# A change to a kernel

A Trainium2 kernel in raw Bass. Each change is traced through the code before it is run; then its result is given, and at the end why.

## The inputs

From the reference program:

~~~python
kernel_name = 'mk_sandwich_d1_jaxref_r4_64e541'
~~~

The reference program's inputs, by name, type and shape:

~~~text
L0_attn_x: float32 [2, 2048, 256]
L0_attn_Wq: float32 [256, 256]
L0_attn_Wk: float32 [256, 256]
L0_attn_Wv: float32 [256, 256]
L0_attn_Wo: float32 [256, 256]
L0_attn_q_norm_w: float32 [16]
L0_attn_k_norm_w: float32 [16]
L0_ffn_w1_w: float32 [1024, 256]
L0_ffn_w1_s: float32 [1024]
L0_ffn_w2_w: float32 [1024, 256]
L0_ffn_w2_s: float32 [1024]
L0_ffn_h1_w: float32 [1024, 1024]
L0_ffn_h1_s: float32 [1024]
L0_ffn_h2_w: float32 [1024, 1024]
L0_ffn_h2_s: float32 [1024]
L0_ffn_w3_w: float32 [256, 1024]
L0_ffn_w3_s: float32 [256]
~~~

## The kernel

This version passes the check below. Parts that the changes do not touch are left out, as marked.

~~~python
from contextlib import ExitStack
import numpy as np
import concourse.bass as bass
from concourse import mybir
F32 = mybir.dt.float32
F32R = mybir.dt.float32r
I32 = mybir.dt.int32
ALU = mybir.AluOpType
ACT = mybir.ActivationFunctionType
AX = mybir.AxisListType
P = 128
B, T, D = 2, 2048, 256
H, HD = 16, 16
HID = 1024
NT = B * T // P
TPB = T // P
DC = D // P
HC = HID // P
QH = 4
NU = B * H // QH
QW = 512
NQT = T // QW
KPQ = QW // P
PARTS = 4 * HD
ROWS = PARTS + 1
PAIRS = QH // 2
STRIP = 32
LN_EPS = 1e-5
RMS_EPS = 1e-6
MASKED = -1e30
TG = 4
NG = NT // TG
MAX_SCORE = 40.0
W_CHUNK = 2048
W_CHUNKS = (2 * D * HID + 2 * HID * HID + HID * D) // P // W_CHUNK
WSTEPS = 12
NPIECE = B * NQT
class Shared:
    pass
class Arena:
    def __init__(self, nc, start):
        self.nc, self.at = nc, start
    def __call__(self, name, shape, dt=F32):
        t = self.nc.alloc_sbuf_tensor_at(name, shape, dt, offset=self.at)
        self.at += -(-4 * int(np.prod(shape[1:])) // 32) * 32
        return t
def at(it, per, n):
    return it * per + n
def wait(eng, sem, value):
    if not isinstance(value, int) or value > 0:
        eng.wait_ge(sem, value)
def wait_apart(eng, passed, sem, value):
    eng.wait_ge(sem, value)
    eng.sem_inc(passed, 1)
class Chain:
    def __init__(self, eng, passed, sem, base=0):
        self.eng, self.passed, self.sem, self.base, self.n = eng, passed, sem, base, 0
    def add(self, ins):
        self.n += 1
        ins.then_inc(self.sem, 1)
    def join(self):
        wait_apart(self.eng, self.passed, self.sem, self.base + self.n)
    def __call__(self, ins):
        self.add(ins)
        self.join()
def ahead(it, j):
    return (it + j // TG, j % TG)
def peeled(eng, n, body):
    body(0, True, False)
    with eng.Fori(1, n - 1) as it:
        body(it, False, False)
    body(n - 1, False, True)
def score_banks():
    out = []
    for qt in reversed(range(NQT)):
        banks, k0 = [], KPQ * qt
        for h in range(QH):
            banks.append(([(k0, h, 0, 512, 0)], [0]))
        for h in range(QH):
            banks.append(([(k0 + 1, h, 128, 384, 0), (k0 + 3, h, 384, 128, 384)], [0, 384]))
        for h in range(2):
            banks.append(([(k0 + 2, h, 256, 256, 0), (k0 + 2, h + 2, 256, 256, 256)], [0, 256]))
        for kb in reversed(range(k0)):
            for h in range(QH):
                banks.append(([(kb, h, 0, 512, 0)], []))
        out.append((qt, banks))
    return out
def score_groups():
    groups = []
    for qt, banks in score_banks():
        cuts = [1] + [2] * ((len(banks) - 2) // 2) + [1]
        assert sum(cuts) == len(banks)
        at_ = 0
        for i, c in enumerate(cuts):
            groups.append((qt, banks[at_:at_ + c], i == len(cuts) - 1))
            at_ += c
    return groups
def in_turn(banks):
    out = []
    for k in range(2):
        for n, (items, _) in enumerate(banks):
            out += [(n, item) for item in items[k:k + 1]]
    return out
GROUPS = score_groups()
NGR = len(GROUPS)
NPB = 9
NSB = 3
LAG = 4
assert NGR % NPB == 0 and NGR % NSB == 0
HAS_TRI = [any(tri for _, tri in banks) for _, banks, _ in GROUPS]
NMASK = sum(HAS_TRI)
FIRST = {}
for _i, (_qt, _banks, _) in enumerate(GROUPS):
    for _items, _ in _banks:
        FIRST.setdefault(_items[0][0] // KPQ, _i)
LAST = {qt: i for i, (qt, _, ends) in enumerate(GROUPS) if ends}
def build(nc, x, wq, wk, wv, wo, qw, kw, cos, sin, wffn, w1s, w2s, h1s, h2s, w3s, out):
    def dram(name, shape):
        return nc.dram_tensor(name, shape, F32, kind="Internal").ap()
    qk_parts = dram("qk_parts", [2, 2, B, H * HD, T])
    v_all = dram("v_all", [NU, P, TPB, QH * STRIP])
    neg_max = dram("neg_max", [B * H, T])
    attn_t = dram("attn_t", [B, H * HD, T])
    with ExitStack() as top:
        g = Shared()
        g.ctx = top
        g.passed = top.enter_context(nc.semaphore("passed"))
        g.kq_in = [top.enter_context(nc.semaphore(f"kq_in{i}")) for i in range(NQT)]
        g.wo_in = top.enter_context(nc.semaphore("wo_in"))
        g.v_in = [top.enter_context(nc.semaphore(f"v_in{i}")) for i in range(NQT)]
        g.psum = top.enter_context(nc.psum_tensor("psum", [P, 8 * QW], F32))
        g.bank = [g.psum[:, i * QW:(i + 1) * QW] for i in range(8)]
        arena = Arena(nc, -(-nc.sbuf_base // 32) * 32)
        g.ident = arena("ident", [P, P])
        g.qk_small = arena("qk_small", [P, 1], I32)
        g.qk_small_f = arena("qk_small_f", [P, 1])
        g.fine = arena("fine", [P, 1], I32)
        g.w_diff = arena("w_diff", [P, W_CHUNKS * 4])
        g.ones = arena("ones", [P, 1])
        g.worst = arena("worst", [P, 1])
        g.warm = arena("warm", [P, 1])
        g.eps = arena("eps", [P, 3])
        weights_at = arena.at
        work_at = weights_at + W_CHUNKS * W_CHUNK * 4
        g.Wr = Arena(nc, weights_at)("Wr", [P, W_CHUNKS, W_CHUNK], F32R)
        g.Wf = Arena(nc, weights_at)("Wf", [P, W_CHUNKS, W_CHUNK])
        work = Arena(nc, work_at)
        g.QT = work("QT", [P, PAIRS, T], F32R)
        g.KT = work("KT", [P, PAIRS, T], F32R)
        g.V = work("V", [P, TPB, QH, STRIP])
        g.o_sb = [work(f"o_sb{i}", [P, QW]) for i in range(2)]
        g.den = work("den", [P, QW])
        g.o_norm = [work(f"o_norm{i}", [P, QW]) for i in range(2)]
        g.staged = work("staged", [P, W_CHUNK])
        g.probs = [work(f"probs{i}", [P, 2 * QW]) for i in range(NPB)]
        after = Arena(nc, work_at)
        g.Wo = after("Wo", [P, DC, D])
        g.S = after("S_scales", [P, 4, HC])
        g.S3 = after("S3", [P, D])
        g.at_in = after("at_in", [P, DC, QW])
        g.x_in = after("x_in", [P, TG, D])
        g.x2 = after("x2", [P, 2, TG, D])
        g.xf = after("xf", [P, TG, D])
        g.st = after("st", [P, 3, TG, 6])
        g.mv = after("mv_ffn", [P, 3, TG, 2])
        g.sd = after("sd", [P, 3, TG])
        g.rs = after("rs", [P, 3, TG])
        g.xs = after("xs", [P, 2, DC, QW], F32R)
        g.xfT = after("xfT", [P, DC, QW])
        first = prep(nc, g, Arena(nc, weights_at), work_at, Arena(nc, work.at), x, wq, wk, wv, qw, kw, cos, sin,
                     qk_parts, v_all)
        heads = attention(nc, g, x, wo, wffn, w1s, w2s, h1s, h2s, w3s, qk_parts, v_all, attn_t, first)
        with nc.Block() as block:
            @block.sync
            def _(sp):
                first.sync(sp)
                heads.load_chunk(sp, 0)
                heads.sync(sp)
            @block.gpsimd
            def _(pool):
                first.gpsimd(pool)
                heads.gpsimd(pool)
            @block.scalar
            def _(act):
                first.scalar(act)
                heads.scalar(act)
            @block.tensor
            def _(pe):
                first.tensor(pe)
                heads.tensor(pe)
            @block.vector
            def _(dve):
                first.vector(dve)
                heads.vector(dve)
        ffn(nc, g, after, Arena(nc, weights_at), wo, wffn, x, qk_parts, v_all, neg_max, attn_t, out)
def prep(nc, g, low, low_end, high, x, wq, wk, wv, qw, kw, cos, sin, qk_parts, v_all):
    ident, passed, bank = g.ident, g.passed, g.bank
    ctx = g.ctx
    def sem(name):
        return ctx.enter_context(nc.semaphore(name + "_p"))
    hi = low("hi", [P, 2, 4, 2 * P], F32R)
    lo = low("lo", [P, 2, 4, 2 * P], F32R)
    X = low("X", [P, NPIECE * TG, D])
    W = low("W", [P, DC, 3 * D])
    T1 = low("T1", [P, TPB, 2, HD])
    T2 = low("T2", [P, TPB, 2, HD])
    norm = low("norm", [P, NPIECE, 2, TG])
    xn = low("xn", [P, 2, D])
    xnT = low("xnT", [P, 2, DC, P])
    sq = low("sq", [P, 2, 2 * D])
    ra = low("ra", [P, 2, 2 * D])
    rb = low("rb", [P, 2, 2 * D])
    rc = low("rc", [P, 2, 2 * D])
    rd = low("rd", [P, 2, 2 * D])
    assert low.at <= low_end
    vst = high("vst", [P, 2, H // QH, 2, QH * STRIP])
    C = high("C", [P, TPB, HD // 2])
    S = high("S", [P, TPB, HD // 2])
# ... lines 219 to 262 left out
    NTILE = NPIECE * TG
    half = HD // 2
    def piece_of(it):
        return NQT - 1 - it % NQT
    def batch_of(it):
        return B - 1 - it // NQT
    xv = x.rearrange("(n j p) d -> n p j d", j=TG, p=P)
    def sync(sp):
        def load_x(it):
            sp.dma_start(X[:, it * TG:(it + 1) * TG, :], xv[batch_of(it) * NQT + piece_of(it)]).then_inc(x_in[it], 16)
# ... lines 273 to 295 left out
        def load(it):
            sp.wait_ge(parts_out[1], (it + 1) * 64)
            sp.wait_ge(v_out[1], (it + 1) * 16)
            load_pair_piece(sp, qk_parts, g.QT, g.KT, 0, piece_of(it), g.kq_in[piece_of(it)])
            load_v_piece(sp, v_all, g.V, 0, piece_of(it), g.v_in[piece_of(it)])
# ... lines 301 to 308 left out
    def gpsimd(pool):
# ... lines 310 to 317 left out
        for n in range(NTILE):
# ... lines 319 to 324 left out
            pool.tensor_tensor(rd[:, s, :].rearrange("p (g d) -> p g d", d=HD),
                               rc[:, s, :].rearrange("p (g d) -> p g d", d=HD),
                               ri[:, s, :].unsqueeze(2).to_broadcast([P, 2 * H, HD]),
                               ALU.mult).then_inc(rd_ready, 1)
    def put_hi(act, n):
        s, it, h = n % 2, n // TG, n % TG // 2
        act.wait_ge(tq_ready, n + 1)
        wait(act, parts_out[h], it * 64)
        nc.scalar.copy(hi[:, h, :, s * P:(s + 1) * P], p_tq[s]).then_inc(hi_ready, 1)
    def scalar(act):
        def group_std(n):
            act.wait_ge(var_ready, n + 1)
            nc.scalar.activation(g_std[:], g_mv[:, :, 1], ACT.Sqrt, bias=g.eps[:, 0:1]).then_inc(std_ready, 1)
        def put_xn(n):
            s, it, j = n % 2, n // TG, n % TG
            act.wait_ge(norm_ready, it + 1)
            wait(act, xt_ready, n - 1)
            nc.scalar.activation(xn[:, s, :], X[:, n, :], ACT.Identity, bias=norm[:, it, 1, j:j + 1],
                                 scale=norm[:, it, 0, j:j + 1]).then_inc(xn_ready, 1)
        def put_xnT(n):
            s = n % 2
            act.wait_ge(xt_ready, n + 1)
            wait(act, qkv_ready, n - 1)
            nc.scalar.copy(xnT[:, s], p_tp[s]).then_inc(xnT_ready, 1)
# ... lines 349 to 355 left out
        for n in range(NTILE):
# ... lines 357 to 369 left out
            nc.scalar.activation(rms[:, s, :], ms[:, s, :], ACT.Sqrt, bias=g.eps[:, 1:2],
                                 scale=1.0 / HD).then_inc(rms_ready, 1)
            if j == 2 and it < NPIECE - 2:
                group_std(it + 2)
            if n >= 2:
                put_hi(act, n - 2)
    def vector(dve):
        step = Chain(dve, passed, dve_step)
        def stats(n, i):
            nc.vector.bn_stats(g_stats[:, i, :], X[:, n * TG + i, :]).then_inc(stat_step, 1)
        def aggregate(n):
            wait_apart(dve, passed, stat_step, (2 * n + 1) * TG)
            for i in range(TG):
                nc.vector.bn_aggr(g_mv[:, i, :], g_stats[:, i, :]).then_inc(stat_step, 1)
            wait_apart(dve, passed, stat_step, (2 * n + 2) * TG)
            dve.nop().then_inc(var_ready, 1)
        def factors(n):
            dve.wait_ge(std_ready, n + 1)
            nc.vector.reciprocal(norm[:, n, 0], g_std[:]).then_inc(rstd_ready, 1)
            wait_apart(dve, passed, rstd_ready, n + 1)
            nc.vector.scalar_tensor_tensor(out=norm[:, n, 1], in0=g_mv[:, :, 0], scalar=-1.0, in1=norm[:, n, 0],
                                           op0=ALU.mult, op1=ALU.mult).then_inc(norm_ready, 1)
            wait_apart(dve, passed, norm_ready, n + 1)
        def all_stats(n):
            dve.wait_ge(x_in[n], 16)
            for i in range(TG):
                stats(n, i)
            aggregate(n)
# ... lines 398 to 417 left out
        def put_lo(n):
            s, it, h = n % 2, n // TG, n % TG // 2
            dve.wait_ge(hi_ready, n + 1)
            wait(dve, parts_out[h], it * 64)
            nc.vector.tensor_tensor(lo[:, h, :, s * P:(s + 1) * P], p_tq[s],
                                    hi[:, h, :, s * P:(s + 1) * P].bitcast(F32),
                                    ALU.subtract).then_inc(lo_ready, 1)
# ... lines 425 to 450 left out
    def turn_x(pe, n):
        s = n % 2
        pe.wait_ge(xn_ready, n + 1)
        wait(pe, xnT_ready, n - 1)
        for c in range(DC):
            ins = pe.transpose(p_tp[s][:, c, :], xn[:, s, c * P:(c + 1) * P], ident[:])
        ins.then_inc(xt_ready, 1)
    def turn_qk(pe, n):
        s = n % 2
        pe.wait_ge(rd_ready, n + 1)
        wait(pe, lo_ready, n - 1)
        for c in range(4):
            ins = pe.transpose(p_tq[s][:, c, :], rd[:, s, c * P:(c + 1) * P], ident[:])
        ins.then_inc(tq_ready, 1)
# ... lines 465 to 483 left out
    parts.sync, parts.gpsimd, parts.scalar, parts.vector, parts.tensor = sync, gpsimd, scalar, vector, tensor
    parts.turn_qk, parts.put_hi, parts.n = turn_qk, put_hi, NTILE
    parts.v_ready, parts.xnT_ready, parts.rb_ready, parts.sq_ready, parts.lo_ready = (
        v_ready, xnT_ready, rb_ready, sq_ready, lo_ready)
    return parts
def rotate(nc, qk, ra, rb, t1, t2):
    half = HD // 2
    qk4, ra4, rb4 = (t.rearrange("p (k h d) -> p k h d", k=2, d=HD) for t in (qk, ra, rb))
    nc.vector.tensor_tensor(ra4, qk4, t1.unsqueeze(2).to_broadcast([P, 2, H, HD]), ALU.mult)
    for a in range(2):
        ins = nc.vector.tensor_tensor(
            rb4[:, :, :, a * half:(a + 1) * half], qk4[:, :, :, (1 - a) * half:(2 - a) * half],
            t2[:, :, a * half:(a + 1) * half].unsqueeze(2).to_broadcast([P, 2, H, half]), ALU.mult)
    return ins
def load_v_piece(sp, v_all, V, u, piece, landed):
    keys = slice(piece * KPQ, (piece + 1) * KPQ)
    sp.dma_start(V[:, keys], v_all.rearrange("u p k (h e) -> u p k h e", e=STRIP)[u, :, keys]).then_inc(landed, 16)
def load_quad_piece(sp, qk_parts, QT, KT, u, piece, landed):
    b, quad = u // (H // QH), u % (H // QH)
    for side, rows in ((0, (0, 0, 1, 1)), (1, (0, 1, 0, 1))):
        for r, part in enumerate(rows):
            src = qk_parts[part, side, b].rearrange("(q h d) t -> q d h t", h=QH, d=HD)[
                quad, :, :, piece * QW:(piece + 1) * QW]
            dst = (QT, KT)[side][r * HD:(r + 1) * HD, :, piece * QW:(piece + 1) * QW].bitcast(F32)
            sp.dma_start(dst, src).then_inc(landed, 16)
def load_pair_piece(sp, qk_parts, QT, KT, u, piece, landed):
    b, quad = u // (H // QH), u % (H // QH)
    for side, rows in ((0, (0, 0, 1, 1)), (1, (0, 1, 0, 1))):
        for half in range(2):
            for r, part in enumerate(rows):
                src = qk_parts[part, side, b].rearrange("(q n f d) t -> q f d n t", n=PAIRS, f=2, d=HD)[
                    quad, half, :, :, piece * QW:(piece + 1) * QW]
                row = half * PARTS + r * HD
                dst = (QT, KT)[side][row:row + HD, :, piece * QW:(piece + 1) * QW].bitcast(F32)
                sp.dma_start(dst, src).then_inc(landed, 16)
def load_shift(sp, neg_max, QT, u, piece, landed):
    src = neg_max.rearrange("(u o h) t -> u o h t", h=QH, o=1)[u, :, :, piece * QW:(piece + 1) * QW]
    sp.dma_start(QT[4 * HD:ROWS, :, piece * QW:(piece + 1) * QW].bitcast(F32), src).then_inc(landed, 16)
def unbounded_attention(nc, g, s_, qk_parts, v_all, neg_max, attn_t):
    ident, passed, ctx = g.ident, g.passed, g.ctx
    def sem(name):
        return ctx.enter_context(nc.semaphore(name + "_u"))
    QS = s_("QS", [P, QH, T], F32R)
    KS = s_("KS", [P, QH, T], F32R)
    V = s_("V_u", [P, TPB, QH, STRIP])
# ... lines 529 to 558 left out
    NR = QH * TPB
    NLOAD = (8 * NQT + 1) * 16
    items = [(qt, kb, h, max(0, kb - KPQ * qt) * P) for qt in range(NQT)
             for kb in [*range(KPQ * qt, KPQ * (qt + 1)), *range(KPQ * qt)] for h in range(QH)]
    NI = len(items)
    cuts = [kb >= KPQ * qt for qt, kb, _, _ in items]
    NCUT = sum(cuts)
    ends = [max(n for n, item in enumerate(items) if item[0] == qt) for qt in range(NQT)]
    def unbounded(eng):
        return eng.If(eng.value_load(g.qk_small[0:1, 0:1], min_val=0, max_val=1) == 0)
# ... lines 569 to 614 left out
    def scalar(act):
        with unbounded(act):
            with act.Fori(0, NU) as u:
                for i, (qt, kb, h, q0) in enumerate(items):
                    act.wait_ge(score_ready, at(u, NI, i + 1))
                    nc.scalar.activation(prob[:, 0:QW - q0], p_one[:, 0:QW - q0],
                                         ACT.Exp).then_inc(prob_ready, 1)
    def tensor(pe):
        with unbounded(pe):
            pe.wait_ge(consts_r, 2)
            pe.wait_ge(ones_ready, 1)
            with pe.Fori(0, NU) as u:
# ... lines 627 to 644 left out
                for i, (qt, kb, h, q0) in enumerate(items):
# ... lines 646 to 650 left out
                    if cuts[i]:
                        n_cut += 1
                        pe.wait_ge(cut_ready, at(u, 2 * NCUT, 2 * n_cut))
                    if kb == KPQ * qt and h == 0:
                        pe.wait_ge(raw_ready, at(u, NQT, qt + 1))
                    pe.matmul(p_out[h * STRIP:(h + 1) * STRIP, q0:QW], V[:, kb, h, :], prob[:, 0:w],
# ... lines 657 to 690 left out
def attention(nc, g, x, wo, wffn, w1s, w2s, h1s, h2s, w3s, qk_parts, v_all, attn_t, prepared):
    QT, KT, V, kq_in, v_in, passed, bank = g.QT, g.KT, g.V, g.kq_in, g.v_in, g.passed, g.bank
    ctx = g.ctx
    def sem(name):
        return ctx.enter_context(nc.semaphore(name))
    o_sb, den, o_norm, staged, probs = g.o_sb, g.den, g.o_norm, g.staged, g.probs
    p_s = [g.psum[:, 2 * QW * i:2 * QW * (i + 1)] for i in range(NSB)]
    p_o = [bank[6], bank[7]]
    w_in = sem("w_staged")
    w_step = sem("w_step")
    scores_ready = sem("scores_ready")
    probs_ready = sem("probs_ready")
    masked = sem("masked")
    probs_used = sem("probs_used")
    o_copied = sem("o_copied")
    den_ready = sem("den_ready")
    rden_ready = sem("rden_ready")
    o_ready = sem("o_ready")
    o_out = [sem(f"o_out{i}") for i in range(2)]
    NDMA = 16 * 16
    p_flag = bank[2][0:1, 0:1]
    s_in = sem("s_in")
    ones_ready = sem("ones_ready")
    worst_ready = sem("worst_ready")
    summed = sem("summed")
    def sum_flags(pe):
        pe.wait_ge(worst_ready, 1)
        pe.wait_ge(ones_ready, 1)
        pe.matmul(p_flag, g.worst[:], g.ones[:], start=True, stop=True).then_inc(summed, 1)
    def put_flag(dve):
        dve.wait_ge(summed, 1)
        nc.vector.scalar_tensor_tensor(out=g.fine[0:1, :], in0=p_flag, scalar=0.0, in1=g.qk_small_f[0:1, :],
                                       op0=ALU.is_le, op1=ALU.mult)
    first = mix_first(nc, g, x, attn_t, [bank[0], bank[1]], "_m", sum_flags, put_flag)
    def load_chunk(sp, chunk):
        sp.dma_start(staged[:], wffn[chunk]).then_inc(w_in, 16)
    def sync(sp):
        for s in range(2):
            sp.nop().then_inc(o_out[s], 64)
        def load_weights(chunk):
            wait_apart(sp, passed, w_step, at(chunk, WSTEPS, WSTEPS))
            load_chunk(sp, chunk)
        def load_qk(u, piece):
            wait_apart(sp, passed, scores_ready, at(u, NGR, LAST[piece] + 1))
            load_pair_piece(sp, qk_parts, QT, KT, u + 1, piece, kq_in[piece])
        def store_o(u, i, load):
            piece = NQT - 1 - i
            b, quad = u // (H // QH), u % (H // QH)
            wait_apart(sp, passed, o_ready, at(u, NQT, i + 1))
            if load:
                load_v_piece(sp, v_all, V, u + 1, piece, v_in[piece])
            for h in range(QH):
                sp.dma_start(attn_t[b].rearrange("(q h d) t -> q h d t", h=QH, d=HD)[
                    quad, h, :, piece * QW:(piece + 1) * QW],
                    o_norm[i % 2][h * STRIP:h * STRIP + HD, :]).then_inc(o_out[i % 2], 16)
        def body(u, chunks, last):
            for i, piece in enumerate(reversed(range(NQT))):
                if not last:
                    load_qk(u, piece)
                store_o(u, i, not last)
                if i < chunks:
                    load_weights(2 * u + i + 1)
        with sp.Fori(0, W_CHUNKS // 2) as u:
            body(u, 2, False)
        with sp.Fori(W_CHUNKS // 2, NU - 1) as u:
            body(u, 0, False)
        body(NU - 1, 0, True)
        load_scales(sp, g, w1s, w2s, h1s, h2s, w3s, s_in)
        for s in range(2):
            sp.wait_ge(o_out[s], (NU * NQT // 2 + 1) * 64)
    def gpsimd(pool):
        def mask(buf, kinds):
            b0 = 0
            while b0 < len(kinds):
                tri, m = kinds[b0], b0 + 1
                if len(tri) == 1:
                    while m < len(kinds) and kinds[m] == tri:
                        m += 1
                    v = buf[:, b0 * QW:m * QW].rearrange("p (n c) -> p n c", c=QW)[:, :, 0:P]
                elif tri:
                    v = buf[:, b0 * QW:m * QW].rearrange("p (a c) -> p a c", c=P)[
                        :, 0:tri[1] // P + 1:tri[1] // P, :]
                if tri:
                    ins = nc.gpsimd.affine_select(out=v, in_=v, compare_op=ALU.is_ge, fill=0.0, base=0,
                                                  pattern=[[0, v.shape[1]], [1, P]],
                                                  channel_multiplier=-1)
                b0 = m
            return ins
        def put_mask(u, i):
            wait_apart(pool, passed, probs_ready, at(u, NGR, i + 1 + NSB))
            mask(probs[i % NPB], [tuple(tri) for _, tri in GROUPS[i][1]]).then_inc(masked, 1)
        MASKS = [i for i in range(NGR) if HAS_TRI[i]]
        with pool.Fori(0, NU) as u:
            for i in MASKS:
                put_mask(u, i)
        pool.memset(g.ones[:], 1.0).then_inc(ones_ready, 1)
    def scalar(act):
        nc.scalar.activation(g.warm[:], g.ident[:, 0:1], ACT.Exp)
        act.nop().then_inc(probs_ready, NSB)
        def body(u, first):
            for i, (qt, banks, ends) in enumerate(GROUPS):
                n = len(banks) * QW
                act.wait_ge(scores_ready, at(u, NGR, i + 1))
                act.wait_ge(probs_used, at(u, NGR, i + 1))
                nc.scalar.activation(probs[i % NPB][:, 0:n], p_s[i % NSB][:, 0:n],
                                     ACT.Exp).then_inc(probs_ready, 1)
                if first and i < 2:
                    prepared.put_hi(act, prepared.n - 2 + i)
        body(0, True)
        with act.Fori(1, NU) as u:
            body(u, False)
        act.wait_ge(scores_ready, NU * NGR)
        for s in range(2):
            act.wait_ge(o_out[s], (NU // B * NQT // 2 + 1) * 64)
        load_wo(act, g, wo)
        first.load(act)
        first.scalar(act)
    def tensor(pe):
        pe.nop().then_inc(probs_used, NPB)
        def scores(u, i):
            qt, banks, _ = GROUPS[i]
            for piece in range(NQT):
                if i == FIRST[piece]:
                    pe.wait_ge(kq_in[piece], at(u, NDMA, NDMA))
            pe.wait_ge(probs_ready, at(u, NGR, i + 1))
            for n, (kb, h, q0, w, c) in in_turn(banks):
                rows = slice((h % 2) * PARTS, (h % 2 + 1) * PARTS)
                ins = pe.matmul(p_s[i % NSB][:, n * QW + c:n * QW + c + w],
                                KT[rows, h // 2, kb * P:(kb + 1) * P],
                                QT[rows, h // 2, qt * QW + q0:qt * QW + q0 + w],
                                start=True, stop=True)
            ins.then_inc(scores_ready, 1)
        def values(u, i):
            qt, banks, ends = GROUPS[i]
            order = NQT - 1 - qt
            if i == 0 or GROUPS[i - 1][0] != qt:
                pe.wait_ge(o_copied, at(u, NQT, order + 1))
            if qt == NQT - 1:
                piece = min(kb for items, _ in banks for kb, *_ in items) // KPQ
                pe.wait_ge(v_in[piece], at(u, 16, 16))
            pe.wait_ge(probs_ready, at(u, NGR, i + 1 + NSB))
            if HAS_TRI[i]:
                pe.wait_ge(masked, at(u, NMASK, sum(HAS_TRI[:i + 1])))
            for n, (items, _) in enumerate(banks):
                for kb, h, q0, w, c in items:
                    ins = pe.matmul(p_o[order % 2][h * STRIP:(h + 1) * STRIP, q0:q0 + w],
                                    V[:, kb, h, :], probs[i % NPB][:, n * QW + c:n * QW + c + w],
                                    start=(kb == KPQ * qt), stop=(kb == (0 if qt else 3)),
                                    skip_group_check=True)
            ins.then_inc(probs_used, 1)
        def body(u, first, last):
            for i in range(0, NGR, 2):
                for k in range(i, i + 2):
                    if k + NSB < NGR:
                        scores(u, k + NSB)
                    elif not last:
                        scores(u + 1, k + NSB - NGR)
                if first and i == 0:
                    prepared.turn_qk(pe, prepared.n - 1)
                if first and i == LAG:
                    pe.wait_ge(prepared.lo_ready, prepared.n)
                for k in range(i, i + 2):
                    if k >= LAG:
                        values(u, k - LAG)
                    elif not first:
                        values(u - 1, NGR + k - LAG)
        pe.wait_ge(prepared.v_ready, prepared.n)
        scores(0, 0)
        pe.wait_ge(prepared.xnT_ready, prepared.n)
        scores(0, 1)
        prepared.turn_qk(pe, prepared.n - 2)
        pe.wait_ge(prepared.rb_ready, prepared.n)
        pe.wait_ge(prepared.sq_ready, prepared.n)
        scores(0, 2)
        assert NSB == 3
        peeled(pe, NU, body)
        for i in range(LAG):
            values(NU - 1, NGR - LAG + i)
        pe.wait_ge(probs_ready, NU * NGR + NSB)
        first.tensor(pe)
    def vector(dve):
        dve.nop().then_inc(o_copied, 2)
        dve.nop().then_inc(w_step, WSTEPS)
        def copy_o(u, i):
            dve.wait_ge(probs_used, at(u, NGR, LAST[NQT - 1 - i] + 1 + NPB))
            nc.vector.tensor_copy(o_sb[i % 2][:], p_o[i % 2]).then_inc(o_copied, 1)
            wait_apart(dve, passed, o_copied, at(u, NQT, i + 1 + 2))
            nc.vector.stream_shuffle(den[:], o_sb[i % 2][:], [HD] * STRIP).then_inc(den_ready, 1)
        def invert(u, i):
            dve.wait_ge(den_ready, at(u, NQT, i + 1))
            nc.vector.reciprocal(den[:], den[:]).then_inc(rden_ready, 1)
        def norm_o(u, i):
            dve.wait_ge(rden_ready, at(u, NQT, i + 1))
            dve.wait_ge(o_out[i % 2], at(u, 128, 64 * (i // 2) + 64))
            nc.vector.tensor_tensor(o_norm[i % 2][:], o_sb[i % 2][:], den[:], ALU.mult).then_inc(o_ready, 1)
        def round_weights(chunk, quarter):
            cols = slice(quarter * QW, (quarter + 1) * QW)
            if quarter == 0:
                wait_apart(dve, passed, w_in, at(chunk, 16, 16))
            nc.vector.tensor_copy(g.Wr[:, chunk, cols], staged[:, cols]).then_inc(w_step, 1)
            wait_apart(dve, passed, w_step, at(chunk, WSTEPS, WSTEPS + 3 * quarter + 1))
            nc.vector.tensor_tensor(staged[:, cols], staged[:, cols], g.Wr[:, chunk, cols].bitcast(F32),
                                    ALU.subtract).then_inc(w_step, 1)
            wait_apart(dve, passed, w_step, at(chunk, WSTEPS, WSTEPS + 3 * quarter + 2))
            nc.vector.tensor_reduce(g.w_diff[:, bass.ds(chunk * 4 + quarter, 1)], staged[:, cols], AX.X, ALU.max,
                                    apply_absolute_value=True).then_inc(w_step, 1)
        for s in range(2):
            dve.wait_ge(g.parts_out[s], NPIECE * 64)
        def body(u, chunks):
            for i in range(NQT):
                copy_o(u, i)
                invert(u, i)
                norm_o(u, i)
                if i < chunks:
                    for quarter in range(4):
                        round_weights(2 * u + i, quarter)
        with dve.Fori(0, W_CHUNKS // 2) as u:
            body(u, 2)
        assert W_CHUNKS % 2 == 1
        body(W_CHUNKS // 2, 1)
        with dve.Fori(W_CHUNKS // 2 + 1, NU) as u:
            body(u, 0)
        dve.wait_ge(w_step, WSTEPS * (W_CHUNKS + 1))
        nc.vector.tensor_reduce(g.worst[:], g.w_diff[:], AX.X, ALU.max).then_inc(worst_ready, 1)
        first.vector(dve)
    parts = Shared()
    parts.load_chunk = load_chunk
    parts.sync, parts.gpsimd, parts.scalar, parts.tensor, parts.vector = sync, gpsimd, scalar, tensor, vector
    return parts
def load_at(eng, g, attn_t, turn, landed):
    eng.dma_start(g.at_in[:], attn_t[turn // (NG // B)].rearrange("(c p) t -> p c t", p=P)[
        :, :, bass.ds((turn % (NG // B)) * QW, QW)]).then_inc(landed, 16)
def load_x(eng, g, x, turn, landed):
    eng.dma_start(g.x_in[:], x.rearrange("(g t p) d -> g p t d", t=TG, p=P)[turn]).then_inc(landed, 16)
def project(pe, g, banks, y_made):
    for j in range(TG):
        for c in range(DC):
            ins = pe.matmul(banks[j // 2][:, (j % 2) * D:(j % 2 + 1) * D], g.at_in[:, c, j * P:(j + 1) * P],
                            g.Wo[:, c, :], start=(c == 0), stop=(c == DC - 1))
        ins.then_inc(y_made, 1)
def turn_xf(pe, g, banks, xt_ready):
    for j in range(TG):
        for c in range(DC):
            col = ((j % 2) * DC + c) * P
            ins = pe.transpose(banks[j // 2][:, col:col + P], g.xf[:, j, c * P:(c + 1) * P], g.ident[:])
        if j % 2:
            ins.then_inc(xt_ready, 1)
def by_token(t, b):
    return t.rearrange("p c (b j t) -> p b j c t", b=2, j=2)[:, b]
def bank_tokens(bank):
    return bank.rearrange("p (j c t) -> p j c t", j=2, c=DC)
def split_xf(nc, dve, g, b, bank, ready, before):
    hi, lo = by_token(g.xs[:, 0], b), by_token(g.xs[:, 1], b)
    nc.vector.tensor_copy(hi, bank_tokens(bank)).then_inc(ready, 1)
    dve.wait_ge(ready, before + 1)
    nc.vector.tensor_tensor(lo, bank_tokens(bank), hi.bitcast(F32), ALU.subtract).then_inc(ready, 1)
def ln_stats(nc, g, step, n, tile, var_ready):
    for j in range(TG):
        step.add(nc.vector.bn_stats(g.st[:, n, j], tile(j)))
    step.join()
    for j in range(TG):
        step.add(nc.vector.bn_aggr(g.mv[:, n, j], g.st[:, n, j]))
    step.join()
    nc.vector.tensor_scalar(g.mv[:, n, :, 1], g.mv[:, n, :, 1], LN_EPS, None, ALU.add).then_inc(var_ready, 1)
def ln_apply(nc, g, step, n, tile, out):
    step(nc.vector.reciprocal(g.rs[:, n], g.sd[:, n]))
    for j in range(TG):
        step.add(nc.vector.tensor_scalar(out(j), tile(j), g.mv[:, n, j, 0:1], g.rs[:, n, j:j + 1],
                                         ALU.subtract, ALU.mult))
MIX_STEPS = 2 * TG + 1 + TG + 1 + 2 * TG + 1 + TG
MIX_X2 = 2 * TG + 1 + TG + 1
def load_scales(sp, g, w1s, w2s, h1s, h2s, w3s, landed):
    for i, w in enumerate((w1s, w2s, h1s, h2s)):
        sp.dma_start(g.S[:, i, :], w).then_inc(landed, 16)
    sp.dma_start(g.S3[:], w3s.partition_broadcast(P)).then_inc(landed, 16)
    sp.wait_ge(landed, 5 * 16)
def load_wo(eng, g, wo):
    eng.dma_start(g.Wo[:], wo.rearrange("(c p) n -> p c n", p=P)).then_inc(g.wo_in, 16)
def mix_first(nc, g, x, attn_t, banks, tag, between_pe=None, between_dve=None):
    passed = g.passed
    def sem(name):
        return g.ctx.enter_context(nc.semaphore(name + tag))
# ... lines 973 to 980 left out
    def load(eng):
        load_at(eng, g, attn_t, 0, at_in)
        load_x(eng, g, x, 0, x_in)
    def wait_loads_used(eng):
        eng.wait_ge(y_made, TG)
        eng.wait_ge(step_m, MIX_X2)
    def tensor(pe):
        pe.wait_ge(g.wo_in, 16)
        pe.wait_ge(at_in, 16)
        project(pe, g, banks, y_made)
        if between_pe:
            between_pe(pe)
        pe.wait_ge(step_m, MIX_STEPS)
        turn_xf(pe, g, banks, xt_ready)
    def scalar(act):
        for n in range(2):
            act.wait_ge(var_ready, n + 1)
            nc.scalar.activation(g.sd[:, n], g.mv[:, n, :, 1], ACT.Sqrt).then_inc(std_ready, 1)
    def vector(dve):
        step = Chain(dve, passed, step_m)
        def y(j):
            return banks[j // 2][:, (j % 2) * D:(j % 2 + 1) * D]
        def x2(j):
            return g.x2[:, 0, j]
# ... lines 1005 to 1010 left out
        step(nc.vector.tensor_tensor(g.x2[:, 0], g.x2[:, 0], g.x_in[:], ALU.add))
        assert step.n == MIX_X2
        ln_stats(nc, g, step, 1, x2, var_ready)
        if between_dve:
            between_dve(dve)
        dve.wait_ge(std_ready, 2)
        ln_apply(nc, g, step, 1, x2, lambda j: g.xf[:, j])
        assert step.n == MIX_STEPS
        for b in range(2):
            dve.wait_ge(xt_ready, b + 1)
# ... lines 1021 to 1026 left out
def ffn(nc, g, s_, low, wo, wffn, x, qk_parts, v_all, neg_max, attn_t, out):
    passed, S, S3, xfT, xs, x2 = g.passed, g.S, g.S3, g.xfT, g.xs, g.x2
    if True:
        def sem(name):
            return g.ctx.enter_context(nc.semaphore(name + "_ffn"))
# ... lines 1032 to 1034 left out
        N_TEMP = 3
# ... lines 1036 to 1041 left out
        NBK = 6
        USES = 2 * HC + HC + HC + TG
        CHUNKS = 3 * HC
        assert USES % NBK == 0 and CHUNKS % N_TEMP == 0
        bank = g.bank[:NBK]
        p_mix = g.bank[NBK:]
# ... lines 1048 to 1069 left out
        LN_STEPS = 2 * TG + 1 + TG
        NPARTS = 2 * CHUNKS
        ov = out.rearrange("(g t p) d -> g p t d", t=TG, p=P)
        def weights(Wx):
            flat = Wx[:].rearrange("p q e -> p (q e)")
            cut, mats = 0, []
            for rows, cols in ((D, HID), (D, HID), (HID, D), (HID, HID), (HID, HID)):
                size = rows // P * cols
                mats.append(flat[:, cut:cut + size].rearrange("p (c n) -> p c n", n=cols))
                cut += size
            return mats
        def by_inputs(eng, program, *general):
            fine = eng.value_load(g.fine[0:1, 0:1], min_val=0, max_val=1)
            with eng.If(fine == 1):
                program(True)
            with eng.If(fine == 0):
                for part in general:
                    part(eng)
                program(False)
        with nc.Block() as block:
            @block.sync
            def _(sp):
                sp.nop().then_inc(out_done, 16)
                def store(turn):
                    sp.dma_start(ov[turn], ob[:]).then_inc(out_done, 16)
                def body(it, first, last):
                    if not last:
                        wait_apart(sp, passed, y_made, at(it, TG, TG))
                        load_at(sp, g, attn_t, (it + 2) % NG, at_in)
                    if not first:
                        wait_apart(sp, passed, ob_ready, it)
                        store(it - 1)
                    if not last:
                        wait_apart(sp, passed, step_m, at(it, MIX_STEPS, MIX_X2))
                        load_x(sp, g, x, (it + 2) % NG, x_in)
# ... lines 1105 to 1119 left out
            def _(pool):
                by_inputs(pool, lambda exact: None, unbounded.gpsimd)
            @block.tensor
            def _(pe):
                def wait_read(it, n):
                    turn, n = (0, n) if n >= 0 else (-1, n + USES)
                    if n >= 4 * HC:
                        pe.wait_ge(y_ready, at(it, TG, TG + TG * turn + n - 4 * HC + 1))
                    elif n >= 2 * HC:
                        pe.wait_ge(h23_ready, at(it, 2 * HC, 2 * HC + 2 * HC * turn + n - 2 * HC + 1))
                    elif n % 2:
                        pe.wait_ge(h1_ready, at(it, HC, 2 + n // 2 + 1))
                    else:
                        pe.wait_ge(gate_ready, at(it, HC, n // 2 + 1))
                def program(exact):
                    W1, W2, W3, H1, H2 = weights(g.Wr if exact else g.Wf)
                    order = [(p, c) for p in range(2) for c in range(HC - 1)] + [(0, HC - 1), (1, HC - 1)]
                    if not exact:
                        pe.wait_ge(w_in, W_CHUNKS * 16)
                    def body(it, first, last):
                        n = 0
                        def use(width, steps, *more):
                            nonlocal n
                            products = (steps,) + more
                            cuts = [range(len(steps) - 2), range(len(steps) - 2, len(steps))] if more else [range(len(steps))]
                            for ks in cuts:
                                for u, product in enumerate(products):
                                    if ks.start == 0:
                                        wait_read(it, n + u - NBK)
                                    for k in ks:
                                        w, m, part = product[k]
                                        if part is not None:
                                            pe.wait_ge(parts_ready, at(it, NPARTS, 2 * N_TEMP + part + 1))
                                        ins = pe.matmul(bank[(n + u) % NBK][:, 0:width], w, m, start=(k == 0),
                                                        stop=(k == len(product) - 1))
                                    if ks.stop == len(product):
                                        ins.then_inc(pe_ready, 1)
                            n += len(products)
                        pe.wait_ge(xs_ready, at(it, 2 * DC, 2 * DC))
                        for m in range(HC):
                            for W in (W1, W2):
                                col = slice(m * P, (m + 1) * P)
                                if exact:
                                    use(QW, [(W[:, c, col], xs[:, p, c, :], None) for p in range(2) for c in range(DC)])
                                else:
                                    use(QW, [(W[:, c, col], xfT[:, c, :], None) for c in range(DC)])
                        if not last:
                            pe.wait_ge(at_in, at(it, 16, 16))
                            project(pe, g, p_mix, y_made)
                        for layer, (W, src_s, src) in enumerate(((H1, ha_s, ha), (H2, hb_s, hb))):
                            if layer == 1 and not last:
                                wait_apart(pe, passed, step_m, at(it, MIX_STEPS, MIX_STEPS))
                                turn_xf(pe, g, p_mix, xt_ready)
                            if not exact:
                                pe.wait_ge(*((h1_ready, at(it, HC, HC + 2)),
                                             (h23_ready, at(it, 2 * HC, 3 * HC)))[layer])
                            for m in range(HC):
                                col = slice(m * P, (m + 1) * P)
                                if exact:
                                    use(QW, [(W[:, c, col], src_s[:, p, c, :],
                                              2 * (layer * HC + c) + p if m == 0 else None) for p, c in order])
                                else:
                                    use(QW, [(W[:, c, col], src[:, c, :], None) for c in range(HC)])
                        if not exact:
                            pe.wait_ge(h23_ready, at(it, 2 * HC, 4 * HC))
                        toks = [slice(j * P, (j + 1) * P) for j in range(TG)]
                        if exact:
                            use(D, *[[(ha_s[:, p, c, toks[j]], W3[:, c, :], 2 * (2 * HC + c) + p if j == 0 else None)
                                      for p, c in order] for j in range(TG)])
                        else:
                            for tok in toks:
                                use(D, [(ha[:, c, tok], W3[:, c, :], None) for c in range(HC)])
# ... lines 1192 to 1194 left out
            def _(act):
                act.nop().then_inc(h23_ready, 2 * HC)
                def tail(turn):
                    act.wait_ge(var_f, turn + 1)
                    nc.scalar.activation(g.sd[:, 2], g.mv[:, 2, :, 1], ACT.Sqrt).then_inc(std_f, 1)
                def program(exact):
                    def body(it, first, last):
                        for m in range(HC):
                            n = 2 * m
                            act.wait_ge(pe_ready, at(it, USES, n + 1))
                            act.wait_ge(h1_ready, at(it, HC, m + 1))
                            nc.scalar.activation(gate[m % 2][:], bank[n % NBK][:], ACT.Silu,
                                                 scale=S[:, 0, m:m + 1]).then_inc(gate_ready, 1)
                        if not first:
                            tail(it - 1)
                        if not last:
                            for k in range(2):
                                act.wait_ge(var_m, at(it, 2, k + 1))
                                nc.scalar.activation(g.sd[:, k], g.mv[:, k, :, 1], ACT.Sqrt).then_inc(std_m, 1)
                        for layer, whole_out in ((2, hb), (3, ha)):
                            for m in range(HC):
                                n = layer * HC + m
                                k = (layer - 1) * HC + m
                                act.wait_ge(pe_ready, at(it, USES, n + 1))
                                if exact:
                                    act.wait_ge(parts_ready, at(it, NPARTS, 2 * k + 2))
                                dst = temp[k % N_TEMP][:] if exact else whole_out[:, m, :]
                                nc.scalar.activation(dst, bank[n % NBK][:], ACT.Gelu,
                                                     scale=S[:, layer, m:m + 1]).then_inc(h23_ready, 1)
# ... lines 1224 to 1227 left out
            def _(dve):
# ... lines 1229 to 1231 left out
                def split(it, k, dst, m):
                    t = temp[k % N_TEMP]
                    nc.vector.tensor_copy(dst[:, 0, m], t[:]).then_inc(parts_ready, 1)
                    dve.wait_ge(parts_ready, at(it, NPARTS, 2 * N_TEMP + 2 * k + 1))
                    nc.vector.tensor_tensor(dst[:, 1, m], t[:], dst[:, 0, m].bitcast(F32),
                                            ALU.subtract).then_inc(parts_ready, 1)
                def y_tile(j):
                    return y[:, j]
                def mix_y(j):
                    return p_mix[j // 2][:, (j % 2) * D:(j % 2 + 1) * D]
                def tail_end(turn, step):
                    dve.wait_ge(std_f, turn + 1)
                    ln_apply(nc, g, step, 2, y_tile, y_tile)
                    step.join()
                    assert step.n == LN_STEPS
                    dve.wait_ge(out_done, at(turn, 16, 16))
                    nc.vector.tensor_tensor(ob[:], y[:], x2[:, turn % 2], ALU.add).then_inc(ob_ready, 1)
                    wait_apart(dve, passed, ob_ready, turn + 1)
                def tail_start(turn):
                    step = Chain(dve, passed, step_f, at(turn, LN_STEPS, 0))
                    wait_apart(dve, passed, y_ready, at(turn, TG, 2 * TG))
                    ln_stats(nc, g, step, 2, y_tile, var_f)
                    return step
                def program(exact):
                    if exact:
                        dve.nop().then_inc(xs_ready, 2 * DC)
                    else:
                        nc.vector.tensor_tensor(xfT[:], xs[:, 0].bitcast(F32), xs[:, 1].bitcast(F32),
                                                ALU.add).then_inc(xs_ready, 2 * DC)
                    def body(it, first, last):
                        for m in range(HC):
                            n = 2 * m + 1
                            dve.wait_ge(pe_ready, at(it, USES, n + 1))
                            dve.wait_ge(gate_ready, at(it, HC, m + 1))
                            if exact:
                                dve.wait_ge(parts_ready, at(it, NPARTS, 2 * m + 2))
                            dst = temp[m % N_TEMP][:] if exact else ha[:, m, :]
                            nc.vector.scalar_tensor_tensor(out=dst, in0=bank[n % NBK][:], scalar=S[:, 1, m:m + 1],
                                                           in1=gate[m % 2][:], op0=ALU.mult,
                                                           op1=ALU.mult).then_inc(h1_ready, 1)
                            if exact:
                                dve.wait_ge(h1_ready, at(it, HC, 2 + m + 1))
                                split(it, m, ha_s, m)
                        if not first:
                            step_t = tail_start(it - 1)
                        if not last:
                            slot = (it + 1) % 2
                            step = Chain(dve, passed, step_m, at(it, MIX_STEPS, 0))
                            wait_apart(dve, passed, y_made, at(it, TG, TG))
                            ln_stats(nc, g, step, 0, mix_y, var_m)
                        if not first:
                            tail_end(it - 1, step_t)
                        if not last:
                            dve.wait_ge(std_m, at(it, 2, 1))
                            ln_apply(nc, g, step, 0, mix_y, lambda j: x2[:, slot, j])
                            step.join()
                            dve.wait_ge(x_in, at(it, 16, 16))
                            step(nc.vector.tensor_tensor(x2[:, slot], x2[:, slot], g.x_in[:], ALU.add))
                            assert step.n == MIX_X2
                            ln_stats(nc, g, step, 1, lambda j: x2[:, slot, j], var_m)
                            dve.wait_ge(std_m, at(it, 2, 2))
                            ln_apply(nc, g, step, 1, lambda j: x2[:, slot, j], lambda j: g.xf[:, j])
                            assert step.n == MIX_STEPS
                        for layer, dst in ((2, hb_s), (3, ha_s)):
                            if exact:
                                for m in range(HC):
                                    dve.wait_ge(h23_ready, at(it, 2 * HC, 2 * HC + (layer - 2) * HC + m + 1))
                                    split(it, (layer - 1) * HC + m, dst, m)
                            if layer == 2 and not last:
                                for b in range(2):
                                    dve.wait_ge(xt_ready, at(it, 2, b + 1))
                                    if exact:
                                        split_xf(nc, dve, g, b, p_mix[b][:], xs_ready, at(it, 2 * DC, 2 * DC + 2 * b))
                                    else:
                                        nc.vector.tensor_copy(by_token(xfT[:], b),
                                                              bank_tokens(p_mix[b][:])).then_inc(xs_ready, 2)
                        for j in range(TG):
                            n = 4 * HC + j
                            dve.wait_ge(pe_ready, at(it, USES, n + 1))
                            nc.vector.tensor_tensor(y[:, j], bank[n % NBK][:, 0:D], S3[:], ALU.mult).then_inc(y_ready, 1)
# ... lines 1312 to 1314 left out
def kernel(L0_attn_x, L0_attn_Wq, L0_attn_Wk, L0_attn_Wv, L0_attn_Wo, L0_attn_q_norm_w, L0_attn_k_norm_w,
# ... lines 1316 to 1319 left out
    def chunks(w):
        w = np.asarray(w).T
        w = w.reshape(-1, P, w.shape[1]).transpose(1, 0, 2).reshape(P, -1, W_CHUNK)
        return w.transpose(1, 0, 2)
    def columns(s):
        return np.ascontiguousarray(np.asarray(s).reshape(HC, P).T)
# ... lines 1326 to 1338 left out
    args = [nc.dram_tensor(n, a.shape, mybir.dt.from_np(a.dtype), kind="ExternalInput").ap()
            for n, a in arrays.items()]
    out = nc.dram_tensor("out", (B * T, D), F32, kind="ExternalOutput").ap()
# ... lines 1342 to 1345 left out
~~~

## The check

Each version is built for the chip and then run in the instruction-level simulator with its race detector on. The run must end, and the outputs must be finite and agree with the reference within bounds. A version can fail by a data race, a semaphore race, a deadlock, NaN or inf, wrong values, a read of memory that it has not written, or a refusal by the build. The simulator fills memory that was never written with NaN and refuses most reads of bytes that still belong to an earlier tile. The race detector takes semaphore waits and drains, with what follows from them, as order. Queue order serves between TensorE's matmuls and transposes, except in the row-tile case below; on another engine it does not order a compute instruction's write after an earlier compute instruction's read, whatever the distance. It also counts as data races, when nothing orders them, two engines on one PSUM bank and 32-partition quadrant, reads included; two matmuls from different row tiles of one tiling mode into one bank and quadrant; and two Pool instructions in which different Q7 cores both read or both write the same 16 partitions, the cores being counted from each operand's start partition. A wait on an engine's compute instruction covers its earlier compute instructions. Most reads of SBUF or PSUM bytes last written under another tensor's name are refused, padding included.

## Change 1, to the kernel above

~~~diff
--- before.py
+++ after.py
@@ -105,7 +105,9 @@
 NGR = len(GROUPS)
 NPB = 9
 NSB = 3
-LAG = 4
+LAG = 3
+CYCLE = 3
+assert NGR % CYCLE == 0 and LAG % CYCLE == 0
 assert NGR % NPB == 0 and NGR % NSB == 0
 HAS_TRI = [any(tri for _, tri in banks) for _, banks, _ in GROUPS]
 NMASK = sum(HAS_TRI)
@@ -839,8 +841,8 @@
                                     skip_group_check=True)
             ins.then_inc(probs_used, 1)
         def body(u, first, last):
-            for i in range(0, NGR, 2):
-                for k in range(i, i + 2):
+            for i in range(0, NGR, CYCLE):
+                for k in range(i, i + CYCLE):
                     if k + NSB < NGR:
                         scores(u, k + NSB)
                     elif not last:
@@ -849,7 +851,7 @@
                     prepared.turn_qk(pe, prepared.n - 1)
                 if first and i == LAG:
                     pe.wait_ge(prepared.lo_ready, prepared.n)
-                for k in range(i, i + 2):
+                for k in range(i, i + CYCLE):
                     if k >= LAG:
                         values(u, k - LAG)
                     elif not first:
~~~

### Trace

1. The hunks, in order.
 - Constants: LAG goes from 4 to 3, CYCLE=3 is added, and two divisibility asserts are added.
 - First loop of TensorE `body`: the step goes from 2 to 3, so three `scores` calls are issued per trip. These touch `p_s` (banks 0 to 5) and the semaphores `probs_ready`, `kq_in` and `scores_ready`.
 - Second loop: three `values` calls per trip, touching `p_o` (banks 6 and 7), `probs`, `masked`, `v_in`, `o_copied` and `probs_used`.
 - The unchanged lines between the loops are `prepared.turn_qk(pe, prepared.n - 1)` at i == 0 and the `lo_ready` wait at i == LAG.

2. Do the asserts hold? Bank counts for qt = 3, 2, 1, 0 are 58, 42, 26 and 10. The cuts give 30, 22, 14 and 6 groups, so NGR = 72. 72 % 3 = 0, 3 % 3 = 0, 72 % 9 = 0. The build gets past them.

3. Does every group still get one `scores` and one `values`? The prologue issues scores 0, 1, 2. Trip i issues scores i+3 to i+5. The last trip, i = 69, issues (u+1, 0..2), skipped when last. Values: i = 3 gives 0 to 2, i = 36 gives 33 to 35, and i = 69 gives 66 to 68. The remaining 69 to 71 come at i = 0 of the next unit, or from the tail `values(NU - 1, NGR - LAG + i)`. Each is issued once and in order.

4. Steady-state slots. `scores(j)` waits for `probs_ready` j+1. With the initial 3, that means exp 0 to j-3 are done, so the `p_s` slot j%3 has been read. In a middle trip i = 36, scores 41 needs exp 38. Exp 38 needs scores 38, issued one trip earlier, and `probs_used` 39. After the initial 9, that is values 0 to 29, while 0 to 32 are already issued. This part runs.

5. Reloads at the unit's edge. At i = 0 of a later unit, scores 3 to 5 precede values(u-1, 69..71). FIRST[2] = 5, because bank 10 lies in group 5, so scores(u, 5) waits for `kq_in[2]`. `load_qk(u-1, 2)` follows only `store_o(u-1, 0)`, which needs order 0's output and not groups 69 to 71. No cycle arises there.

6. The first unit's hand-over is different: can scores 5 be reached before `turn_qk(n-1)`? At i = 0 the PE stream is now scores 3, scores 4, scores 5, and only then `prepared.turn_qk(pe, prepared.n - 1)`. Before the change it was scores 3, scores 4, then `turn_qk`.
 - scores(0,3) waits for `probs_ready` 4, which is exp 0.
 - scores(0,4) waits for 5, which is exp 1.
 - scores(0,5) waits for `at(0, 72, 6)` = 6, which is exp 2, with the initial `then_inc(probs_ready, NSB)` giving 3.

7. The ScalarE stream in `body(0, True)` is exp 0, `put_hi(n-2)`, exp 1, `put_hi(n-1)`, exp 2, by `if first and i < 2`. `put_hi` opens with `act.wait_ge(tq_ready, n + 1)`. For tile NTILE-1 that is `tq_ready` >= NTILE. `turn_qk` is the printed incrementer, one per tile, and the last tile's increment comes from the call that stands after scores 5.

8. Followed through: `put_hi(n-2)` is satisfied by the prologue's `turn_qk(pe, prepared.n - 2)`, and exp 1 takes `probs_ready` to 5. ACT then stops at `tq_ready` >= NTILE. PE issues scores 3 and 4 and stops at `probs_ready` >= 6. Exp 2 stands behind ACT's wait, and the last transpose stands behind PE's wait. Could another increment release either one? `probs_ready` is incremented only by the initial nop and by the exps. Part of prep's `tensor` is left out, but a second turn of tile NTILE-1 there would duplicate the printed call, and no printed line points to one. The engines' streams are in order, and the Trainium skill's page on TensorE lets only LDWEIGHTS move ahead, not a transpose past a semaphore wait. The cycle is closed.

9. Remaining place: the `lo_ready` wait at i == LAG still matches i = 3 and precedes values 0, so the first write into `p_o` would remain guarded. It is never reached. No operand, shape or allocation changes.

10. Weighing: steady-state slots, reload waits and coverage hold. The hand-over cycle is certain on every schedule: PE waits for exp 2, exp 2 waits behind `put_hi(n-1)`, and that waits for a transpose queued after scores 5. It is met at the start of the attention phase, before any value product. The forecast is a deadlock.

Verdict before the run: it deadlocks (chance of passing: 3 in 100).

### Result

The version deadlocked.

~~~text
DeadlockException: Deadlock detected!
simulate(): machine quiescent with 11 timeline(s) still parked — deadlock:
  Core 0: ACT waits for PE, PE waits for ACT.
  The program has branches, so an instruction said to be still to come may never run.
  Core 0: ACT is stuck at I-2034 (EventSemaphore, just before kernel.py:335): tq_ready_p (Sem141) is 31 and must be >= 32. PE I-3194 (Matmult, kernel.py:465) would add 1, but comes 7 instructions after I-3186, where PE is stuck.
  Core 0: PE is stuck at I-3186 (Matmult, kernel.py:820): probs_ready (Sem151) is 5 and must be >= 6. ACT I-2038 (Activation, kernel.py:797) would add 1, but comes 3 instructions after I-2034, where ACT is stuck; 141 more instructions would add to it.
  Core 0: DVE is stuck at I-5628 (EventSemaphore, just before kernel.py:424): hi_ready_p (Sem142) is 31 and must be >= 32. ACT I-2035 (TensorCopy, kernel.py:335) would add 1, but comes 1 instruction after I-2034, where ACT is stuck.
  Core 0: PL is stuck at I-1358 (EventSemaphore, just before kernel.py:776): probs_ready (Sem151) is 5 and must be >= 6. ACT I-2038 (Activation, kernel.py:797) would add 1, but comes 3 instructions after I-2034, where ACT is stuck; 141 more instructions would add to it.
  Core 0: SP is stuck at I-344 (DMACopy, kernel.py:297): hi_ready_p (Sem142) is 31 and must be >= 32. ACT I-2035 (Te
~~~

## Trying a fix

Steps 6 to 8 found this: PE at I-3186 needs `probs_ready` 6, while ACT at I-2034 needs `tq_ready_p` 32 from I-3194. A repair must queue `prepared.turn_qk(pe, prepared.n - 1)` before scores 5, as before the change. The three-group trips can stay. The message is cut in SP's line.

~~~diff
--- before.py
+++ after.py
@@ -844,10 +844,10 @@
             for i in range(0, NGR, CYCLE):
                 for k in range(i, i + CYCLE):
+                    if first and k == 2:
+                        prepared.turn_qk(pe, prepared.n - 1)
                     if k + NSB < NGR:
                         scores(u, k + NSB)
                     elif not last:
                         scores(u + 1, k + NSB - NGR)
-                if first and i == 0:
-                    prepared.turn_qk(pe, prepared.n - 1)
                 if first and i == LAG:
                     pe.wait_ge(prepared.lo_ready, prepared.n)
~~~

The order becomes scores 3, scores 4, the last transpose, scores 5, as in the passing kernel, so ACT can pass `put_hi` and reach exp 2. The `lo_ready` wait still precedes values 0. Scores 8 needs exp 5, and exp 8 needs only the initial nine of `probs_used`, so the first trips close. The left-out bank of `p_tq` is a small risk, since its order against the scores is unchanged. A pass is likely. Chance of passing: 94 in 100.

The patched version passed the check.

The pass confirms that the moved call breaks the cycle and that trips of three groups with `LAG = 3` meet the check; the patched version was not run on a chip. The patch cures the fault by restoring the queue order around scores 5 and adds no wait. It gives up only the unbroken run of three score groups in the first unit's first trip. The try's remark on the bank of `p_tq` rests on left-out lines. Its "must" is too strict: ScalarE issuing `put_hi(n-1)` after exp 2 would also break this cycle.

## Why change 1 failed

The rule comes from the code and the message: each queue stops at its unmet wait, so a call that feeds the other engine must stand ahead of any wait that needs work queued behind that engine's wait for the call. Two scores per trip had put `turn_qk` before scores 5. A chip would hang too (not run); the Trainium skill's page on debugging hangs names unsatisfiable semaphore waits as a cause.

The trace in hindsight. The forecast before the run was right. Steps 6 to 8 decided it and hold.

Step 5 is false in "follows only `store_o(u-1, 0)`". In the SP stream `load_qk` of piece 3 also stands before it, and while u-1 is below 5 so does `load_weights(2 * u + i + 1)`. The cycle found does not depend on this, and the patched version's pass agrees that the reloads close no cycle.

Step 1 miscounts: the diff adds one `assert` statement with two divisibility conditions, not two asserts. This changes nothing in the forecast.

Step 8 left a doubt over prep's partly unseen `tensor`. The message settles it: it gives the transpose queued behind the stuck PE instruction as the missing `tq_ready` increment. Step 9's claim about `p_o` rests on left-out bank assignments.

To carry over. When a change regroups how many items an engine issues per trip, replay the first trip with the one-off hand-over calls in both engines' queues, and check that no wait issued earlier needs an instruction queued behind the other engine's wait for the hand-over call.
